# A change to a kernel

A Trainium2 kernel in raw Bass. Each change is traced through the code before it is run; then its result is given, and at the end why.

## The inputs

From the reference program:

~~~python
kernel_name = 'mk_macaron_d1_jaxref_r8_d968ab'
_drawn_inputs = setup_inputs
def setup_inputs(seed: int=0):
    np.random.seed(seed)
    _w = jnp.asarray
    def _L0_attn_setup():
        import jax, jax.numpy as jnp
        import numpy as np
        D_MODEL = 128
        N_HEADS = 4
        N_KV_HEADS = 2
        HEAD_DIM = D_MODEL // N_HEADS
        N_REP = N_HEADS // N_KV_HEADS
        EPS_RMS = 1e-06
        EPS_NORM = 1e-12
        def _rmsnorm(x, w):
            var = jnp.mean(jnp.square(x), axis=-1, keepdims=True)
            return x * jax.lax.rsqrt(var + EPS_RMS) * w
        def _l2norm(x):
            n = jnp.sqrt(jnp.sum(jnp.square(x), axis=-1, keepdims=True))
            return x / jnp.maximum(n, EPS_NORM)
        key = jax.random.key(seed)
        ks = jax.random.split(key, 8)
        B, L = (2, 512)
        s = 0.02
        return {'x': jax.random.normal(ks[0], (B, L, D_MODEL), dtype=jnp.float32), 'norm_w': jnp.ones((D_MODEL,), dtype=jnp.float32), 'Wq': jax.random.normal(ks[1], (D_MODEL, N_HEADS * HEAD_DIM), dtype=jnp.float32) * s, 'Wk': jax.random.normal(ks[2], (D_MODEL, N_KV_HEADS * HEAD_DIM), dtype=jnp.float32) * s, 'Wv': jax.random.normal(ks[3], (D_MODEL, N_KV_HEADS * HEAD_DIM), dtype=jnp.float32) * s, 'Wo': jax.random.normal(ks[4], (N_HEADS * HEAD_DIM, D_MODEL), dtype=jnp.float32) * s, 'gate': jnp.asarray(0.1, dtype=jnp.float32), 'log_temperature': jnp.asarray(np.log(10.0), dtype=jnp.float32)}
    _L0_attn_in = _L0_attn_setup()
    def _L0_ffn_setup():
        import jax, jax.numpy as jnp
        import numpy as np
        DIM = 128
        HIDDEN = 384
        SCALE = 1.0 / 127.0
        def _dequant(w_int, dtype):
            return w_int.astype(dtype) * jnp.asarray(SCALE, dtype)
        key = jax.random.key(seed)
        k_x, k_g, k_u, k_d = jax.random.split(key, 4)
        x = jax.random.normal(k_x, (4, 256, DIM), dtype=jnp.float32)
        w_gate = jax.random.randint(k_g, (HIDDEN, DIM), -127, 128, dtype=jnp.int32)
        w_up = jax.random.randint(k_u, (HIDDEN, DIM), -127, 128, dtype=jnp.int32)
        w_down = jax.random.randint(k_d, (DIM, HIDDEN), -127, 128, dtype=jnp.int32)
        return {'x': x, 'w_gate': w_gate, 'w_up': w_up, 'w_down': w_down}
    _L0_ffn_in = _L0_ffn_setup()
    _d = {'L0_attn_x': _L0_attn_in['x'], 'L0_attn_norm_w': _L0_attn_in['norm_w'], 'L0_attn_Wq': _L0_attn_in['Wq'], 'L0_attn_Wk': _L0_attn_in['Wk'], 'L0_attn_Wv': _L0_attn_in['Wv'], 'L0_attn_Wo': _L0_attn_in['Wo'], 'L0_attn_gate': _L0_attn_in['gate'], 'L0_attn_log_temperature': _L0_attn_in['log_temperature'], 'L0_ffn_w_gate': _L0_ffn_in['w_gate'], 'L0_ffn_w_up': _L0_ffn_in['w_up'], 'L0_ffn_w_down': _L0_ffn_in['w_down']}
    _x0 = _d['L0_attn_x']
    _d['L0_attn_x'] = jax.random.normal(jax.random.fold_in(jax.random.key(seed), 1), (8, 1024, 128), dtype=_x0.dtype)
    del _x0
    return _d
def setup_inputs(seed=0):
    import zlib
    import numpy as np
    out = dict(_drawn_inputs(seed))
    spreads = {'L0_attn_norm_w': (1.0, 0.6)}
    factors = {'L0_attn_Wq': 64.0, 'L0_attn_Wk': 64.0, 'L0_attn_Wv': 64.0, 'L0_attn_Wo': 64.0}
    for name, (base, spread) in spreads.items():
        noise = np.random.default_rng([zlib.crc32(name.encode()), seed]).standard_normal(out[name].shape)
        drawn = base * np.exp(spread * noise) if base else spread * noise
        out[name] = jnp.asarray(drawn.astype(out[name].dtype))
    for name, factor in factors.items():
        out[name] = (out[name] * factor).astype(out[name].dtype)
    return out
~~~

## The kernel

This version passes the check below.

~~~python
import concourse.bass as bass
from concourse import mybir
from contextlib import ExitStack
dt = mybir.dt
ALU = mybir.AluOpType
ACT = mybir.ActivationFunctionType
AXX = mybir.AxisListType.X
def macaron_kernel(nc, x, norm_w, wq, wk, wv, wo, gate, log_temp, w_gate, w_up, w_down, out):
    f32, f16, bf16, i32 = dt.float32, dt.float16, dt.bfloat16, dt.int32
    P = 128
    B, L, D = x.shape
    HID = w_gate.shape[0]
    NJ = HID // P
    DQ, DK = wq.shape[1], wk.shape[1]
    HD = 32
    NH, NKV = DQ // HD, DK // HD
    NQK = NH + NKV
    TPC = 4
    CH = TPC * P
    NT = B * L // P
    NC = NT // TPC
    TPB = L // P
    QCS = L // CH
    LN_EPS, RMS_EPS, L2_MIN = 1e-5, 1e-6, 1e-12
    QSCALE = 64.0
    MASKED = -3e38
    xt = x.rearrange("b l d -> (b l) d").rearrange("(t p) d -> p t d", p=P)
    ot = out.rearrange("b l d -> (b l) d").rearrange("(t p) d -> p t d", p=P)
    ctx = ExitStack()
    with ctx:
        def sb(name, shape, d=f32):
            return ctx.enter_context(nc.sbuf_tensor(name, shape, d))
        def sem(name):
            return ctx.enter_context(nc.semaphore(name))
        X = sb("X", [P, NT, D])
        ident16 = sb("ident16", [P, P], f16)
        ident32 = sb("ident32", [P, P])
        causal = sb("causal", [P, P], bf16)
        ones32 = sb("ones32", [P, HD])
        eps_ln = sb("eps_ln", [P, TPC])
        eps_rms = sb("eps_rms", [P, TPC])
        one = sb("one", [P, TPC])
        nhalf = sb("nhalf", [P, TPC * NQK])
        w_int = sb("w_int", [P, 3 * NJ, P], i32)
        w_flt = sb("w_flt", [P, 3 * NJ, P])
        w_nat = sb("w_nat", [P, 2, 3 * NJ, P], f16)
        WT = sb("WT", [P, 2, 3 * NJ, P], f16)
        qkvo = sb("qkvo", [P, DQ + 2 * DK + D])
        QKVO = sb("QKVO", [P, 2, DQ + 2 * DK + D], f16)
        NQKV = DQ + 2 * DK
        normw = sb("normw", [P, 1])
        colmax = sb("colmax", [P, 4])
        m4 = sb("m4", [4, 4])
        pw = sb("pw", [P, 4])
        ipw = sb("ipw", [P, 4])
        lomax = sb("lomax", [P, 1])
        lo1 = sb("lo1", [1, 1])
        loflag = sb("loflag", [1, 1], i32)
        k_silu = sb("k_silu", [P, 1])
        k_isilu = sb("k_isilu", [P, 1])
        k_ffn = sb("k_ffn", [P, 1])
        k_lim = sb("k_lim", [P, 1])
        k_exp = sb("k_exp", [P, 1])
        k_wo = sb("k_wo", [P, 1])
        gate_t = sb("gate_t", [P, 1])
        lt_t = sb("lt_t", [P, 1])
        bns = sb("bns", [P, TPC, 6])
        MV = [sb(f"MV{i}", [P, TPC, 2]) for i in range(2)]
        RS = [sb(f"RS{i}", [P, TPC]) for i in range(2)]
        XN = [sb(f"XN{i}", [P, TPC, P]) for i in range(2)]
        XS = [sb(f"XS{i}", [P, 2, TPC, P], f16) for i in range(2)]
        XT = [sb(f"XT{i}", [P, 2, CH], f16) for i in range(2)]
        SG = [sb(f"SG{i}", [P, CH]) for i in range(NJ)]
        H = [sb(f"H{i}", [P, CH]) for i in range(NJ)]
        HH = [sb(f"HH{i}", [P, NJ, CH], f16) for i in range(2)]
        HL = [sb(f"HL{i}", [P, NJ, CH], f16) for i in range(2)]
        rv = [sb(f"rv{i}", [P, TPC]) for i in range(2)]
        RMS = [sb(f"RMS{i}", [P, TPC]) for i in range(2)]
        A1 = [sb(f"A1{i}", [P, TPC]) for i in range(2)]
        B1 = [sb(f"B1{i}", [P, TPC]) for i in range(2)]
        SQ = sb("SQ", [P, TPC, NQK * HD])
        SS = [sb(f"SS{i}", [P, TPC, NQK]) for i in range(2)]
        R = [sb(f"R{i}", [P, TPC, NQK]) for i in range(2)]
        QN = [sb(f"QN{i}", [P, TPC, NQK, HD]) for i in range(2)]
        ST = [sb(f"ST{i}", [P, TPC, NQK, 4, HD], f16) for i in range(2)]
        QT = [sb(f"QT{i}", [P, NH, L], f16) for i in range(2)]
        KT = [sb(f"KT{i}", [P, NKV, L], f16) for i in range(2)]
        V = [sb(f"V{i}", [P, TPB, NQKV]) for i in range(2)]
        PT = [sb(f"PT{i}", [P, NH, CH]) for i in range(2)]
        PVS = sb("PVS", [P, 2, CH])
        RD = sb("RD", [P, CH])
        bridge = sb("bridge", [P, 1])
        ON = sb("ON", [P, CH])
        OH = sb("OH", [P, CH], f16)
        OL = sb("OL", [P, CH], f16)
        bank = [ctx.enter_context(nc.psum_tensor(f"bank{i}", [P, 2, CH], f32)) for i in range(4)]
        GU = bank[0:NJ]
        XP = bank[3][:, 0, :].bitcast(f16).rearrange("p (s n) -> p s n", s=2)
        DN = bank[3][:, 1, :].rearrange("p (t d) -> p t d", t=TPC)
        SP_ = bank[0:2]
        PVD = bank[2][:, :, :]
        MB = [bank[3][:, i, :] for i in range(2)]
        s_xl = [sem(f"s_xl{i}") for i in range(2)]
        s_xin = [sem(f"s_xin{i}") for i in range(2)]
        (s_w, s_wo_in, s_one, s_wready, s_wprep, s_wt, s_wpe, s_kact, s_const) = [sem("s_" + n) for n in (
            "w", "wo_in", "one", "wready", "wprep", "wt", "wpe", "kact", "const")]
        (s_stat, s_rstd, s_xn, s_xh, s_xp, s_xt, s_gu, s_silu, s_h, s_hh, s_hl, s_dn,
         s_res, s_out) = [sem("s_" + n) for n in (
            "stat", "rstd", "xn", "xh", "xp", "xt", "gu", "silu", "h", "hh", "hl", "dn",
            "res", "out")]
        (a_stat, a_rstd, a_coef, a_xn, a_y, a_xh, a_xl, a_sq, a_ss, a_r, a_qn, a_hi, a_h2, a_lo, a_full,
         a_free, a_cp, a_s, a_exp, a_pv, a_pvc, a_rd, a_on, a_oh, a_ol) = [sem("a_" + n) for n in (
            "stat", "rstd", "coef", "xn", "y", "xh", "xl", "sq", "ss", "r", "qn", "hi", "h2", "lo",
            "full", "free", "cp", "s", "exp", "pv", "pvc", "rd", "on", "oh", "ol")]
        block = ctx.enter_context(nc.Block())
        def drive(eng, step, n, head, tail):
            for i in range(head):
                step(i, i)
            with eng.Fori(0, (n - head - tail) // 2) as it:
                for u in range(2):
                    step(head + u, it * 2 + (head + u))
            for i in range(n - tail, n):
                step(i, i)
        def tiles(c):
            return X[:, bass.ds(c * TPC, TPC), :] if not isinstance(c, int) else \
                X[:, c * TPC:(c + 1) * TPC, :]
        def tile(c, t):
            if isinstance(c, int):
                return X[:, c * TPC + t, :]
            return X[:, bass.ds(c * TPC + t, 1), :].rearrange("p t d -> p (t d)")
        def ffn_x_lo(e, k, c, ph):
            e.wait_ge(s_xh, c + NC * ph + 1)
            e.tensor_tensor(XS[k % 2][:, 1, :, :], XN[k % 2][:, :, :], XS[k % 2][:, 0, :, :],
                            ALU.subtract).then_inc(s_xl[k % 2], 2)
        def ffn_dve(e, ph):
            def stats(k, c):
                if ph == 0:
                    e.wait_ge(s_xin[k % 2], (c - k % 2) * 8 + 16)
                g = c + NC * ph
                if k >= 1 or ph:
                    e.wait_ge(s_stat, 2 * g)
                for t in range(TPC):
                    i = e.bn_stats(bns[:, t, :], tile(c, t))
                i.then_inc(s_stat, 1)
            def aggregate(k, c):
                for t in range(TPC):
                    i = e.bn_aggr(MV[k % 2][:, t, :], bns[:, t, :])
                i.then_inc(s_stat, 1)
            def normalise(k, c):
                g = c + NC * ph
                e.wait_ge(s_rstd, 2 * g + 2)
                if k >= 2 or ph:
                    e.wait_ge(s_xl[k % 2], g - k % 2)
                for t in range(TPC):
                    i = e.tensor_scalar(XN[k % 2][:, t, :], tile(c, t), MV[k % 2][:, t, 0:1],
                                        RS[k % 2][:, t:t + 1], ALU.subtract, ALU.mult)
                i.then_inc(s_xn, 1)
            def hidden(k, c, j):
                n = (c + NC * ph) * NJ + j
                e.wait_ge(s_silu, n + 1)
                if k >= 1 or ph:
                    e.wait_ge(s_hh, n - NJ + 1)
                    e.wait_ge(s_hl, n - NJ + 1)
                e.scalar_tensor_tensor(H[j][:, :], SG[j][:, :], k_isilu[:, 0:1], GU[j][:, 1, :],
                                       ALU.mult, ALU.mult).then_inc(s_h, 1)
            def residual(k, c):
                e.wait_ge(s_dn, c + NC * ph + 1)
                e.scalar_tensor_tensor(tiles(c), DN, k_ffn[:, 0:1], tiles(c),
                                       ALU.mult, ALU.add).then_inc(s_res, 1)
            def step(k, c):
                if k + 3 < NC:
                    e.wait_ge(s_stat, 2 * (c + 3 + NC * ph) + 1)
                if k + 2 < NC:
                    normalise(k + 2, c + 2)
                if k + 3 < NC:
                    aggregate(k + 3, c + 3)
                hidden(k, c, 0)
                hidden(k, c, 1)
                if k + 2 < NC and k % 2:
                    ffn_x_lo(e, k + 2, c + 2, ph)
                hidden(k, c, 2)
                if k + 4 < NC:
                    stats(k + 4, c + 4)
                if k >= 1:
                    residual(k - 1, c - 1)
            for c in range(4):
                stats(c, c)
                if c < 3:
                    e.wait_ge(s_stat, 2 * (c + NC * ph) + 1)
                    aggregate(c, c)
                if c < 2:
                    normalise(c, c)
                if c == 1:
                    ffn_x_lo(e, c, c, ph)
            drive(e, step, NC, 4, 4)
            residual(NC - 1, NC - 1)
        def ffn_pool(e, ph):
            def rstd(k, c):
                g = c + NC * ph
                e.wait_ge(s_stat, 2 * g + 2)
                if k >= 2 or ph:
                    e.wait_ge(s_xn, g - 1)
                e.tensor_tensor(RS[k % 2][:, :], MV[k % 2][:, :, 1], eps_ln[:, :], ALU.add)\
                    .then_inc(s_rstd, 1)
                e.wait_ge(s_rstd, 2 * g + 1)
                e.tensor_tensor(RS[k % 2][:, :], RS[k % 2][:, :], nhalf[:, 0:TPC], ALU.pow)\
                    .then_inc(s_rstd, 1)
            def h_lo(k, c, j):
                n = (c + NC * ph) * NJ + j
                e.wait_ge(s_hh, n + 1)
                e.tensor_tensor(HL[k % 2][:, j, :], H[j][:, :], HH[k % 2][:, j, :],
                                ALU.subtract).then_inc(s_hl, 1)
            def step(k, c):
                if k >= 1:
                    h_lo(k - 1, c - 1, 1)
                    h_lo(k - 1, c - 1, 2)
                if k + 2 < NC and not k % 2:
                    ffn_x_lo(e, k + 2, c + 2, ph)
                if k + 3 < NC:
                    rstd(k + 3, c + 3)
                h_lo(k, c, 0)
            for c in range(3):
                rstd(c, c)
                if c == 0:
                    ffn_x_lo(e, c, c, ph)
            drive(e, step, NC, 4, 4)
            h_lo(NC - 1, NC - 1, 1)
            h_lo(NC - 1, NC - 1, 2)
        def ffn_act(e, ph):
            def x_hi(k, c):
                g = c + NC * ph
                e.wait_ge(s_xn, g + 1)
                if k >= 2 or ph:
                    e.wait_ge(s_xp, g - 1)
                e.activation(XS[k % 2][:, 0, :, :], XN[k % 2][:, :, :], ACT.Copy).then_inc(s_xh, 1)
            def xt_out(k, c):
                e.wait_ge(s_xp, c + NC * ph + 1)
                e.activation(XT[k % 2][:, :, :], XP, ACT.Copy).then_inc(s_xt, 1)
            def silu(k, c, j):
                n = (c + NC * ph) * NJ + j
                e.wait_ge(s_gu, n + 1)
                if k >= 1 or ph:
                    e.wait_ge(s_h, n - NJ + 1)
                e.activation(SG[j][:, :], GU[j][:, 0, :], ACT.Silu, scale=k_silu[:, 0:1])\
                    .then_inc(s_silu, 1)
            def h_hi(k, c, j):
                n = (c + NC * ph) * NJ + j
                e.wait_ge(s_h, n + 1)
                if j == 0 and (k >= 2 or ph):
                    e.wait_ge(s_dn, c + NC * ph - 1)
                e.activation(HH[k % 2][:, j, :], H[j][:, :], ACT.Copy)\
                    .then_inc(s_hh, 1)
            def step(k, c):
                if k >= 1:
                    h_hi(k - 1, c - 1, 2)
                silu(k, c, 0)
                if k + 2 < NC:
                    x_hi(k + 2, c + 2)
                silu(k, c, 1)
                if k + 1 < NC:
                    xt_out(k + 1, c + 1)
                h_hi(k, c, 0)
                silu(k, c, 2)
                h_hi(k, c, 1)
            for c in range(2):
                x_hi(c, c)
            xt_out(0, 0)
            drive(e, step, NC, 4, 4)
            h_hi(NC - 1, NC - 1, 2)
        def ffn_pe(e, ph, low):
            def x_t(k, c):
                g = c + NC * ph
                e.wait_ge(s_xl[k % 2], g - k % 2 + 2)
                if k >= 1 or ph:
                    e.wait_ge(s_xt, g)
                for part in range(2):
                    for t in range(TPC):
                        i = e.transpose(XP[:, part, t * P:(t + 1) * P], XS[k % 2][:, part, t, :],
                                        ident16[:, :])
                i.then_inc(s_xp, 1)
            def gate_up(k, c, j):
                n = (c + NC * ph) * NJ + j
                if j == 0:
                    e.wait_ge(s_xt, c + NC * ph + 1)
                if k >= 1 or ph:
                    e.wait_ge(s_h, n - NJ + 1)
                for w in range(2):
                    passes = [(0, 0), (0, 1)] + [(1, 0)] * low
                    for a, (wp, xp) in enumerate(passes):
                        i = e.matmul(GU[j][:, w, :], WT[:, wp, w * NJ + j, :], XT[k % 2][:, xp, :],
                                     start=a == 0, stop=a == len(passes) - 1)
                i.then_inc(s_gu, 1)
            def down(k, c):
                g = c + NC * ph
                e.wait_ge(s_hl, (g + 1) * NJ)
                if k >= 1 or ph:
                    e.wait_ge(s_res, g)
                for t in range(TPC):
                    passes = [(hp, wp, j) for hp, wp in [(0, 0), (1, 0)] + [(0, 1)] * low
                              for j in range(NJ)]
                    for a, (hp, wp, j) in enumerate(passes):
                        i = e.matmul(DN[:, t, :],
                                     (HH, HL)[hp][k % 2][:, j, t * P:(t + 1) * P],
                                     WT[:, wp, 2 * NJ + j, :], start=a == 0,
                                     stop=a == len(passes) - 1)
                i.then_inc(s_dn, 1)
            def step(k, c):
                for j in range(NJ):
                    gate_up(k, c, j)
                    if j == 0 and k + 1 < NC:
                        x_t(k + 1, c + 1)
                if k >= 1:
                    down(k - 1, c - 1)
            x_t(0, 0)
            drive(e, step, NC, 4, 4)
            down(NC - 1, NC - 1)
        groups = [(qc, i) for qc in range(QCS) for i in range(TPC * (qc + 1))]
        NG = len(groups)
        G0 = TPC
        USES = {0: [("x", 0), ("x", 1)], 1: [("qkv", 0, 0), ("qkv", 0, 1)],
                2: [("qkv", 1, 0), ("qkv", 1, 1)], 3: [("wo", 1)],
                7: [("t", 0, 0), ("t", 0, 1)], 8: [("t", 0, 2), ("wo", 0)],
                10: [("t", 1, 0), ("t", 1, 1)], 11: [("t", 1, 2)]}
        FIRST = [("x", 0), ("x", 1)] + [("qkv", h, c) for h in range(2) for c in range(2)] + \
                [("t", h, j) for h in range(2) for j in range(3)]
        def uses_in(k, g):
            return [u for u in USES.get(g, [])
                    if not (u[0] != "wo" and k == B - 1) and not (u == ("wo", 1) and k == 0)]
        seq = [(None, u) for u in FIRST] + [(k, u) for k in range(B) for g in range(NG)
                                            for u in uses_in(k, g)] + [(B, ("wo", 1))]
        reads = {a_cp: 0, a_free: 0}
        USE = {}
        for n, (k, u) in enumerate(seq):
            s = a_cp if u[0] == "qkv" else a_free
            reads[s] += 1
            USE[k, u] = (n, s, reads[s])
        PER = {a_cp: 4, a_free: 10, a_full: 14}
        def at_batch(s, k, b, v):
            return v if k is None or isinstance(b, int) else v + (b - k) * PER[s]
        def await_full(e, k, b, u):
            n = USE[k, u][0]
            e.wait_ge(a_full, at_batch(a_full, k, b, n + 1))
            return MB[n % 2]
        def await_read(e, k, b, u):
            n, s, v = USE[k, u]
            e.wait_ge(s, at_batch(s, k, b, v))
        def width(g):
            qc, i = groups[g]
            return CH - max(0, i - TPC * qc) * P
        def att_pe(e):
            def scores(k, b, g, hp):
                qc, i = groups[g]
                n = width(g)
                q0 = (qc + 1) * CH - n
                G = b * NG + g
                if k * NG + g >= 1:
                    e.wait_ge(a_exp, 2 * G + hp - 1)
                if hp == 0 and i == 0:
                    u = ("t", qc, 2)
                    await_read(e, *((k - 1, b - 1) if k else (None, None)), u)
                diag = i >= TPC * qc
                for h in range(2):
                    o = SP_[hp][:, h, 0:n]
                    i_ = e.matmul(o, KT[k % 2][:, hp, i * P:(i + 1) * P],
                                  QT[k % 2][:, 2 * hp + h, q0:q0 + n], start=True, stop=True)
                if diag:
                    for h in range(2):
                        i_ = e.matmul(SP_[hp][:, h, 0:P], ident16[:, :], causal[:, :], start=False,
                                      stop=True, skip_group_check=True)
                i_.then_inc(a_s, 1)
            def weigh(k, b, g):
                qc, i = groups[g]
                n = width(g)
                G = b * NG + g
                e.wait_ge(a_exp, 2 * G + 2)
                if i == 0 and k * QCS + qc >= 1:
                    e.wait_ge(a_pvc, b * QCS + qc)
                done = i >= TPC * qc
                for h in range(NH):
                    v0 = DQ + DK + HD * (h // 2)
                    e.matmul(PVD[HD * h:HD * h + HD, 0, CH - n:CH], V[k % 2][:, i, v0:v0 + HD],
                             PT[g % 2][:, h, 0:n], start=i == 0, stop=done, skip_group_check=True)
                for h in range(NH):
                    i_ = e.matmul(PVD[HD * h:HD * h + HD, 1, CH - n:CH], ones32[:, :],
                                  PT[g % 2][:, h, 0:n], start=i == 0, stop=done,
                                  skip_group_check=True)
                i_.then_inc(a_pv, 1)
            def use(k, b, u):
                rb = 0 if k is None else b + 1 if u[0] != "wo" else b - u[1]
                n = USE[k, u][0]
                q = n % 2
                if n >= 2:
                    pk, pu = seq[n - 2]
                    if k is None or isinstance(b, int):
                        await_read(e, pk, pk, pu)
                    else:
                        await_read(e, pk, b + (pk - k), pu)
                m16 = MB[q].bitcast(f16)
                if u[0] == "x":
                    half = u[1]
                    e.wait_ge(a_xl, rb * 2 + half + 1)
                    for part in range(2):
                        for t in range(TPC):
                            i_ = e.transpose(m16[:, (part * TPC + t) * P:(part * TPC + t + 1) * P],
                                             XS[half][:, part, t, :], ident16[:, :])
                elif u[0] == "qkv":
                    half = u[1]
                    await_read(e, k, b, ("x", half))
                    for t in range(2):
                        tt = 2 * u[2] + t
                        for a, (xp, wp) in enumerate([(0, 0), (1, 0), (0, 1)]):
                            i_ = e.matmul(MB[q][:, t * NQKV:(t + 1) * NQKV],
                                          XT[half][:, xp, tt * P:(tt + 1) * P],
                                          QKVO[:, wp, 0:NQKV], start=a == 0, stop=a == 2)
                elif u[0] == "t":
                    e.wait_ge(a_lo, rb * 2 + u[1] + 1)
                    e.wait_ge(a_h2, rb * 2 + u[1] + 1)
                    for h in range(2):
                        for t in range(TPC):
                            i_ = e.transpose(
                                m16[:, (h * TPC + t) * P:(h * TPC + t + 1) * P],
                                ST[u[1]][:, t, 2 * u[2] + h, :, :].rearrange("p s d -> p (s d)"),
                                ident16[:, :])
                else:
                    e.wait_ge(a_ol, rb * 2 + u[1] + 1)
                    for t in range(TPC):
                        for a, (o_, wp) in enumerate([(OH, 0), (OL, 0), (OH, 1)]):
                            i_ = e.matmul(MB[q][:, t * P:(t + 1) * P], o_[:, t * P:(t + 1) * P],
                                          QKVO[:, wp, NQKV:], start=a == 0, stop=a == 2)
                i_.then_inc(a_full, 1)
            for u in FIRST:
                use(None, None, u)
            scores(0, 0, 0, 0)
            scores(0, 0, 0, 1)
            def step(k, b):
                for g in range(NG):
                    if g + 1 < NG:
                        scores(k, b, g + 1, 0)
                        scores(k, b, g + 1, 1)
                    elif k + 1 < B:
                        scores(k + 1, b + 1, 0, 0)
                        scores(k + 1, b + 1, 0, 1)
                    weigh(k, b, g)
                    for u in uses_in(k, g):
                        use(k, b, u)
            drive(e, step, B, 1, 3)
            use(B, B, ("wo", 1))
        def att_act(e):
            def exps(k, b, g):
                n = width(g)
                G = b * NG + g
                for hp in range(2):
                    e.wait_ge(a_s, 2 * G + hp + 1)
                    if hp == 0 and k * NG + g >= 2:
                        e.wait_ge(a_pv, G - 1)
                    e.activation(PT[g % 2][:, 2 * hp:2 * hp + 2, 0:n], SP_[hp][:, :, 0:n], ACT.Exp,
                                 scale=k_exp[:, 0:1]).then_inc(a_exp, 1)
            def x_hi(m, half, k, b):
                e.wait_ge(a_xn, m + 1)
                if m is not half:
                    await_full(e, k, b, ("x", half))
                e.activation(XS[half][:, 0, :, :], XN[half][:, :, :], ACT.Copy).then_inc(a_xh, 1)
            def qkv_out(kk, m, k, b, half):
                for c in range(2):
                    src = await_full(e, k, b, ("qkv", half, c))
                    t0 = half * TPC + 2 * c
                    e.activation(V[kk % 2][:, t0:t0 + 2, :], src.rearrange("p (t n) -> p t n", t=2),
                                 ACT.Copy).then_inc(a_cp, 1)
                await_read(e, k, b, ("qkv", half, 1))
                t0 = half * TPC
                if not (isinstance(m, int) and m < 1):
                    e.wait_ge(a_ss, 2 * m - 1)
                e.activation(SQ[:, :, :], V[kk % 2][:, t0:t0 + TPC, 0:DQ + DK], ACT.Square)\
                    .then_inc(a_sq, 1)
            def stack_hi(m, half):
                e.wait_ge(a_qn, m + 1)
                e.activation(ST[half][:, :, :, 0, :], QN[half][:, :, :, :], ACT.Copy).then_inc(a_hi, 1)
            def o_hi(m):
                e.wait_ge(a_on, m + 1)
                e.activation(OH[:, :], ON[:, :], ACT.Copy).then_inc(a_oh, 1)
            def pv_out(m, G, first=False):
                e.wait_ge(a_pv, G)
                if not first:
                    e.wait_ge(a_on, m)
                e.activation(PVS[:, :, :], PVD, ACT.Copy).then_inc(a_pvc, 1)
            for half in range(2):
                x_hi(half, half, None, None)
            for half in range(2):
                qkv_out(0, half, None, None, half)
            for half in range(2):
                stack_hi(half, half)
            for half in range(2):
                x_hi(2 + half, half, None, None)
            exps(0, 0, 0)
            def step(k, b):
                m0 = 2 * (b + 1)
                for g in range(NG):
                    if g == 0 and k >= 1:
                        pv_out(b * 2 - 1, b * NG)
                    if g == G0:
                        pv_out(b * 2, b * NG + G0, k == 0)
                    if g + 1 < NG:
                        exps(k, b, g + 1)
                    elif k + 1 < B:
                        exps(k + 1, b + 1, 0)
                    if g == 2 and k >= 1:
                        o_hi(b * 2 - 1)
                    if g == 6:
                        o_hi(b * 2)
                    if k + 1 < B:
                        if g in (1, 2):
                            qkv_out(k + 1, m0 + (g == 2), k, b, int(g == 2))
                        if g in (5, 7):
                            stack_hi(m0 + (g == 7), int(g == 7))
                    if k + 2 < B and g in (9, 10):
                        x_hi(m0 + 2 + (g == 10), int(g == 10), k, b)
            drive(e, step, B, 1, 3)
            pv_out(B * 2 - 1, B * NG)
            o_hi(B * 2 - 1)
        def att_pool(e):
            def rstds(m, half):
                e.wait_ge(a_stat, 2 * m + 2)
                if not (isinstance(m, int) and m < 2):
                    e.wait_ge(a_y, m - 1)
                e.tensor_tensor(rv[half][:, :], MV[half][:, :, 1], eps_ln[:, :], ALU.add).then_inc(a_coef, 1)
                e.wait_ge(a_coef, 5 * m + 1)
                e.tensor_tensor(RMS[half][:, :], rv[half][:, :], eps_rms[:, :], ALU.mult).then_inc(a_coef, 1)
                e.wait_ge(a_coef, 5 * m + 2)
                e.tensor_tensor(RMS[half][:, :], RMS[half][:, :], MV[half][:, :, 1], ALU.add)
                e.tensor_tensor(rv[half][:, :], rv[half][:, :], nhalf[:, 0:TPC], ALU.pow).then_inc(a_coef, 1)
                e.wait_ge(a_coef, 5 * m + 3)
                e.tensor_tensor(RMS[half][:, :], RMS[half][:, :], nhalf[:, 0:TPC], ALU.pow).then_inc(a_rstd, 1)
                e.tensor_tensor(A1[half][:, :], rv[half][:, :], one[:, :], ALU.add).then_inc(a_coef, 1)
                e.tensor_tensor(B1[half][:, :], rv[half][:, :], MV[half][:, :, 0], ALU.mult).then_inc(a_coef, 1)
            def x_lo(m, half):
                e.wait_ge(a_xh, m + 1)
                e.tensor_tensor(XS[half][:, 1, :, :], XN[half][:, :, :], XS[half][:, 0, :, :],
                                ALU.subtract).then_inc(a_xl, 1)
            def norms(m, half):
                e.wait_ge(a_ss, 2 * m + 2)
                if not (isinstance(m, int) and m < 2):
                    e.wait_ge(a_qn, m - 1)
                e.tensor_tensor(R[half][:, :, :], SS[half][:, :, :],
                                nhalf[:, :].rearrange("p (t h) -> p t h", t=TPC), ALU.pow)\
                    .then_inc(a_r, 1)
            def stack_lo(m, half):
                e.wait_ge(a_hi, m + 1)
                e.tensor_tensor(ST[half][:, :, 0:NH, 2, :], QN[half][:, :, 0:NH, :],
                                ST[half][:, :, 0:NH, 0, :], ALU.subtract)
                e.tensor_tensor(ST[half][:, :, NH:NQK, 1, :], QN[half][:, :, NH:NQK, :],
                                ST[half][:, :, NH:NQK, 0, :], ALU.subtract).then_inc(a_lo, 1)
            def o_lo(m):
                e.wait_ge(a_oh, m + 1)
                e.tensor_tensor(OL[:, :], ON[:, :], OH[:, :], ALU.subtract).then_inc(a_ol, 1)
            for half in range(2):
                rstds(half, half)
                x_lo(half, half)
            norms(0, 0)
            norms(1, 1)
            stack_lo(0, 0)
            stack_lo(1, 1)
            for half in range(2):
                rstds(2 + half, half)
                x_lo(2 + half, half)
            def step(k, b):
                m0 = 2 * (b + 1)
                nxt = k + 1 < B
                if k >= 1:
                    o_lo(b * 2 - 1)
                if nxt:
                    norms(m0, 0)
                    norms(m0 + 1, 1)
                    stack_lo(m0, 0)
                o_lo(b * 2)
                if k + 2 < B:
                    rstds(m0 + 2, 0)
                if nxt:
                    stack_lo(m0 + 1, 1)
                if k + 2 < B:
                    rstds(m0 + 3, 1)
                    x_lo(m0 + 2, 0)
                    x_lo(m0 + 3, 1)
            drive(e, step, B, 1, 3)
            o_lo(B * 2 - 1)
        def att_dve(e):
            def stats(m, c, half):
                if not (isinstance(m, int) and m < 2):
                    e.wait_ge(a_coef, 5 * m - 5)
                if not (isinstance(m, int) and m < 1):
                    e.wait_ge(a_stat, 2 * m)
                for t in range(TPC):
                    i = e.bn_stats(bns[:, t, :], tile(c, t))
                i.then_inc(a_stat, 1)
                e.wait_ge(a_stat, 2 * m + 1)
                e.memset(bridge[:, :], 0.0)
                for t in range(TPC):
                    i = e.bn_aggr(MV[half][:, t, :], bns[:, t, :])
                i.then_inc(a_stat, 1)
            def normalise(m, c, half):
                e.wait_ge(a_rstd, m + 1)
                if not (isinstance(m, int) and m < 2):
                    e.wait_ge(a_xl, m - 1)
                for t in range(TPC):
                    i = e.tensor_scalar(XN[half][:, t, :], tile(c, t), MV[half][:, t, 0:1],
                                        RMS[half][:, t:t + 1], ALU.subtract, ALU.mult)
                i.then_inc(a_xn, 1)
            def add_norm(m, c, half):
                e.wait_ge(a_coef, 5 * m + 5)
                e.wait_ge(a_xn, m + 1)
                for t in range(TPC):
                    i = e.tensor_scalar(tile(c, t), tile(c, t), A1[half][:, t:t + 1], B1[half][:, t:t + 1],
                                        ALU.mult, ALU.subtract)
                i.then_inc(a_y, 1)
            def xt_out(k, b, half):
                src = await_full(e, k, b, ("x", half))
                e.tensor_copy(XT[half][:, :, :], src.bitcast(f16).rearrange("p (s n) -> p s n", s=2))\
                    .then_inc(a_free, 1)
            def sums(m, half):
                e.wait_ge(a_sq, m + 1)
                if not (isinstance(m, int) and m < 2):
                    e.wait_ge(a_r, m - 1)
                e.tensor_reduce(SS[half][:, :, :], SQ[:, :, :].rearrange("p t (h d) -> p t h d", d=HD),
                                AXX, ALU.add).then_inc(a_ss, 1)
                e.wait_ge(a_ss, 2 * m + 1)
                e.tensor_scalar(SS[half][:, :, :], SS[half][:, :, :], 1.0 / (QSCALE * QSCALE), k_lim[:, 0:1],
                                ALU.mult, ALU.max).then_inc(a_ss, 1)
            def unit(kk, m, half):
                e.wait_ge(a_r, m + 1)
                if not (isinstance(m, int) and m < 2):
                    e.wait_ge(a_lo, m - 1)
                t0 = half * TPC
                e.tensor_tensor(
                    QN[half][:, :, :, :],
                    V[kk % 2][:, t0:t0 + TPC, 0:DQ + DK].rearrange("p t (h d) -> p t h d", d=HD),
                    R[half][:, :, :].unsqueeze(3).to_broadcast([P, TPC, NQK, HD]), ALU.mult)\
                    .then_inc(a_qn, 1)
            def stack_hi2(m, half):
                e.wait_ge(a_hi, m + 1)
                e.tensor_copy(ST[half][:, :, 0:NH, 1, :], ST[half][:, :, 0:NH, 0, :])
                e.tensor_copy(ST[half][:, :, NH:NQK, 2, :], ST[half][:, :, NH:NQK, 0, :]).then_inc(a_h2, 1)
            def t_out(kk, k, b, half, j):
                src = await_full(e, k, b, ("t", half, j)).bitcast(f16)
                src = src.rearrange("p (h n) -> p h n", h=2)
                cols = slice(half * CH, half * CH + CH)
                dst = QT[kk % 2][:, 2 * j:2 * j + 2, cols] if j < 2 else KT[kk % 2][:, :, cols]
                e.tensor_copy(dst, src).then_inc(a_free, 1)
            def o_norm(m, first=False):
                e.wait_ge(a_pvc, m + 1)
                if not first:
                    e.wait_ge(a_ol, m)
                e.reciprocal(RD[:, :], PVS[:, 1, :]).then_inc(a_rd, 1)
                e.wait_ge(a_rd, m + 1)
                e.tensor_tensor(ON[:, :], PVS[:, 0, :], RD[:, :], ALU.mult).then_inc(a_on, 1)
            def wo_out(k, b, u, c):
                src = await_full(e, k, b, u).rearrange("p (t d) -> p t d", t=TPC)
                e.scalar_tensor_tensor(tiles(c), src, k_wo[:, 0:1], tiles(c), ALU.mult, ALU.add)\
                    .then_inc(a_free, 1)
            for half in range(2):
                stats(half, half, half)
                normalise(half, half, half)
                add_norm(half, half, half)
            for half in range(2):
                xt_out(None, None, half)
            sums(0, 0)
            sums(1, 1)
            for half in range(2):
                unit(0, half, half)
                stack_hi2(half, half)
                for j in range(3):
                    t_out(0, None, None, half, j)
            for half in range(2):
                stats(2 + half, 2 + half, half)
                normalise(2 + half, 2 + half, half)
                add_norm(2 + half, 2 + half, half)
            def step(k, b):
                m0 = (b + 1) * 2
                nxt = k + 1 < B
                if nxt:
                    xt_out(k, b, 0)
                    xt_out(k, b, 1)
                if k >= 1:
                    o_norm(b * 2 - 1)
                if nxt:
                    sums(m0, 0)
                    sums(m0 + 1, 1)
                if k >= 1:
                    wo_out(k, b, ("wo", 1), b * 2 - 1)
                if nxt:
                    unit(k + 1, m0, 0)
                o_norm(b * 2, k == 0)
                if nxt:
                    stack_hi2(m0, 0)
                    if k + 2 < B:
                        stats(m0 + 2, m0 + 2, 0)
                    unit(k + 1, m0 + 1, 1)
                    if k + 2 < B:
                        stats(m0 + 3, m0 + 3, 1)
                    stack_hi2(m0 + 1, 1)
                    for j in range(3):
                        t_out(k + 1, k, b, 0, j)
                    if k + 2 < B:
                        normalise(m0 + 2, m0 + 2, 0)
                wo_out(k, b, ("wo", 0), b * 2)
                if k + 2 < B:
                    normalise(m0 + 3, m0 + 3, 1)
                if nxt:
                    for j in range(3):
                        t_out(k + 1, k, b, 1, j)
                if k + 2 < B:
                    add_norm(m0 + 2, m0 + 2, 0)
                    add_norm(m0 + 3, m0 + 3, 1)
            drive(e, step, B, 1, 3)
            o_norm(B * 2 - 1)
            wo_out(B, B, ("wo", 1), B * 2 - 1)
        def at(v):
            return [[0, P], [1, 1]]
        @block.sync
        def _(e):
            e.dma_start(X[:, 0:TPC, :], xt[:, 0:TPC, :]).then_inc(s_xin[0], 16)
            e.dma_start(w_int[:, 0:NJ, :], w_gate.rearrange("(j p) d -> p j d", p=P)).then_inc(s_w, 16)
            e.dma_start(w_int[:, NJ:2 * NJ, :], w_up.rearrange("(j p) d -> p j d", p=P))\
                .then_inc(s_w, 16)
            e.dma_start(w_int[:, 2 * NJ:3 * NJ, :], w_down.rearrange("d (j p) -> d j p", p=P))\
                .then_inc(s_w, 16)
            e.dma_start(X[:, TPC:2 * TPC, :], xt[:, TPC:2 * TPC, :]).then_inc(s_xin[1], 16)
            for c in range(2, NC):
                e.wait_ge(s_xin[c % 2], (c // 2) * 16)
                e.dma_start(X[:, c * TPC:(c + 1) * TPC, :], xt[:, c * TPC:(c + 1) * TPC, :])\
                    .then_inc(s_xin[c % 2], 16)
            for c in range(NC):
                e.wait_ge(s_res, NC + c + 1)
                e.dma_start(ot[:, c * TPC:(c + 1) * TPC, :], X[:, c * TPC:(c + 1) * TPC, :])\
                    .then_inc(s_out, 16)
            e.wait_ge(s_out, NC * 16)
        @block.gpsimd
        def _(e):
            e.memset(ident16[:, :], 0.0)
            e.memset(ident32[:, :], 0.0)
            e.memset(causal[:, :], 0.0)
            e.memset(ones32[:, :], 1.0)
            e.memset(nhalf[:, :], -0.5)
            e.memset(eps_ln[:, :], LN_EPS)
            e.memset(eps_rms[:, :], RMS_EPS)
            e.memset(one[:, :], 1.0)
            e.memset(ST[0][:, :, :, 3, :], 0.0)
            e.memset(ST[1][:, :, :, 3, :], 0.0).then_inc(s_const, 1)
            e.wait_ge(s_const, 1)
            e.memset(ST[0][:, :, NH:NQK, 3, 0:1], 1.0)
            e.memset(ST[1][:, :, NH:NQK, 3, 0:1], 1.0)
            for m in (ident16, ident32):
                e.affine_select(out=m[:, :], in_=m[:, :], compare_op=ALU.not_equal, fill=1.0, base=0,
                                pattern=[[-1, P]], channel_multiplier=1)
            e.affine_select(out=causal[:, :], in_=causal[:, :], compare_op=ALU.is_ge, fill=MASKED,
                            base=0, pattern=[[1, P]], channel_multiplier=-1).then_inc(s_const, 1)
            ffn_pool(e, 0)
            att_pool(e)
            ffn_pool(e, 1)
        @block.scalar
        def _(e):
            e.dma_start(qkvo[:, 0:DQ], wq).then_inc(s_wo_in, 16)
            e.dma_start(qkvo[:, DQ:DQ + DK], wk).then_inc(s_wo_in, 16)
            e.dma_start(qkvo[:, DQ + DK:NQKV], wv).then_inc(s_wo_in, 16)
            e.dma_start(qkvo[:, NQKV:], wo).then_inc(s_wo_in, 16)
            e.dma_start(normw[:, :], norm_w.rearrange("(p a) -> p a", a=1)).then_inc(s_wo_in, 16)
            e.dma_start(gate_t[:, :], bass.AP(gate.tensor, 0, at(0))).then_inc(s_wo_in, 16)
            e.dma_start(lt_t[:, :], bass.AP(log_temp.tensor, 0, at(0))).then_inc(s_wo_in, 16)
            e.wait_ge(s_wo_in, 7 * 16)
            e.activation(k_exp[:, :], lt_t[:, :], ACT.Exp).then_inc(s_kact, 1)
            e.wait_ge(s_wready, 1)
            ffn_act(e, 0)
            att_act(e)
            ffn_act(e, 1)
        @block.vector
        def _(e):
            n = [0]
            def link(i):
                n[0] += 1
                i.then_inc(s_one, 1)
                e.wait_ge(s_one, n[0])
            e.wait_ge(s_w, 3 * 16)
            link(e.tensor_copy(w_flt[:, :, :], w_int[:, :, :]))
            e.tensor_reduce(colmax[:, 0:1], w_flt[:, 0:2 * NJ, :].rearrange("p a b -> p (a b)"), AXX,
                            ALU.max, apply_absolute_value=True)
            e.tensor_reduce(colmax[:, 1:2], w_flt[:, 2 * NJ:, :].rearrange("p a b -> p (a b)"), AXX,
                            ALU.max, apply_absolute_value=True)
            e.wait_ge(s_wo_in, 7 * 16)
            link(e.tensor_scalar(qkvo[:, 0:NQKV], qkvo[:, 0:NQKV], normw[:, 0:1], None, ALU.mult))
            e.tensor_reduce(colmax[:, 2:3], qkvo[:, 0:NQKV], AXX, ALU.max, apply_absolute_value=True)
            e.tensor_reduce(colmax[:, 3:4], qkvo[:, NQKV:], AXX, ALU.max, apply_absolute_value=True)\
                .then_inc(s_wprep, 1)
            e.wait_ge(s_wpe, 1)
            link(e.tensor_reduce(m4[:, 0:1], bank[0][0:4, 0, 0:P], AXX, ALU.max))
            link(e.tensor_scalar(m4[:, 1:2], m4[:, 0:1], 1e-30, None, ALU.max))
            link(e.tensor_scalar(m4[:, 2:3].bitcast(i32), m4[:, 1:2].bitcast(i32), 0x7f800000, None,
                                 ALU.bitwise_and))
            e.tensor_scalar(m4[:, 3:4], m4[:, 2:3], 2.0, None, ALU.mult).then_inc(s_wprep, 1)
            e.wait_ge(s_wpe, 2)
            link(e.tensor_copy(pw[:, :], bank[1][:, 0, 0:4]))
            link(e.tensor_scalar(ipw[:, :].bitcast(i32), pw[:, :].bitcast(i32), -1.0,
                                 float(0x7f000000), ALU.mult, ALU.add))
            link(e.tensor_scalar(w_flt[:, 0:2 * NJ, :], w_flt[:, 0:2 * NJ, :], ipw[:, 0:1], None,
                                 ALU.mult))
            link(e.tensor_scalar(w_flt[:, 2 * NJ:, :], w_flt[:, 2 * NJ:, :], ipw[:, 1:2], None,
                                 ALU.mult))
            link(e.tensor_copy(w_nat[:, 0, :, :], w_flt[:, :, :]))
            link(e.tensor_tensor(w_nat[:, 1, :, :], w_flt[:, :, :], w_nat[:, 0, :, :], ALU.subtract))
            e.tensor_reduce(lomax[:, :], w_nat[:, 1, :, :].rearrange("p a b -> p (a b)"), AXX,
                            ALU.max, apply_absolute_value=True).then_inc(s_wprep, 1)
            e.wait_ge(s_wpe, 3)
            link(e.tensor_reduce(lo1[:, :], bank[1][0:1, 1, 0:P], AXX, ALU.max))
            e.tensor_scalar(loflag[:, :], lo1[:, :], 0.0, None, ALU.is_gt).then_inc(s_wprep, 1)
            w16 = WT[:, :, :, :].rearrange("p s j n -> p (s j) n")
            for r in range(3):
                e.wait_ge(s_wpe, 4 + r)
                lo, hi = 8 * r, min(8 * r + 8, 6 * NJ)
                src = bank[2 + r // 2][:, r % 2, :].bitcast(f16).rearrange("p (j n) -> p j n", n=P)
                e.tensor_copy(w16[:, lo:hi, :], src[:, 0:hi - lo, :])
            link(e.tensor_scalar(qkvo[:, 0:NQKV], qkvo[:, 0:NQKV], ipw[:, 2:3], None, ALU.mult))
            link(e.tensor_scalar(qkvo[:, NQKV:], qkvo[:, NQKV:], ipw[:, 3:4], None, ALU.mult))
            link(e.tensor_copy(QKVO[:, 0, :], qkvo[:, :]))
            link(e.tensor_tensor(QKVO[:, 1, :], qkvo[:, :], QKVO[:, 0, :], ALU.subtract))
            link(e.tensor_scalar(k_silu[:, :], pw[:, 0:1], 1.0 / 127.0, None, ALU.mult))
            link(e.reciprocal(k_isilu[:, :], k_silu[:, :]))
            link(e.tensor_scalar(k_ffn[:, :], k_silu[:, :], k_silu[:, 0:1], 0.5 / 127.0, ALU.mult,
                                 ALU.mult))
            link(e.tensor_scalar(k_ffn[:, :], k_ffn[:, :], pw[:, 1:2], None, ALU.mult))
            link(e.tensor_scalar(k_lim[:, :], ipw[:, 2:3], ipw[:, 2:3], None, ALU.mult))
            link(e.tensor_scalar(k_lim[:, :], k_lim[:, :], (L2_MIN / QSCALE) ** 2, 1e-37, ALU.mult,
                                 ALU.max))
            link(e.tensor_scalar(k_wo[:, :], gate_t[:, :], pw[:, 2:3], pw[:, 3:4], ALU.mult, ALU.mult))
            e.wait_ge(s_kact, 1)
            e.tensor_scalar(k_exp[:, :], k_exp[:, :], 1.0 / (QSCALE * QSCALE), None, ALU.mult)\
                .then_inc(s_wready, 1)
            e.wait_ge(s_const, 2)
            ffn_dve(e, 0)
            att_dve(e)
            ffn_dve(e, 1)
        @block.tensor
        def _(e):
            e.wait_ge(s_const, 2)
            e.wait_ge(s_wprep, 1)
            e.matmul(bank[0][0:4, 0, 0:P], colmax[:, :], ident32[:, :], is_transpose=True,
                     start=True, stop=True).then_inc(s_wpe, 1)
            e.wait_ge(s_wprep, 2)
            e.matmul(bank[1][:, 0, 0:4], m4[:, 3:4].to_broadcast([4, P]), ident32[0:4, 0:4],
                     start=True, stop=True).then_inc(s_wpe, 1)
            e.wait_ge(s_wprep, 3)
            e.matmul(bank[1][0:1, 1, 0:P], lomax[:, :], ident32[:, :], is_transpose=True,
                     start=True, stop=True).then_inc(s_wpe, 1)
            blocks = [(s, j) for s in range(2) for j in range(3 * NJ)]
            for r in range(3):
                dst = bank[2 + r // 2][:, r % 2, :].bitcast(f16)
                for a, (s, j) in enumerate(blocks[8 * r:8 * r + 8]):
                    i = e.transpose(dst[:, a * P:(a + 1) * P], w_nat[:, s, j, :], ident16[:, :])
                i.then_inc(s_wpe, 1)
            e.wait_ge(s_wready, 1)
            low = e.value_load(loflag[0:1, 0:1], min_val=0, max_val=1)
            def ffn(ph):
                with e.If(low > 0):
                    ffn_pe(e, ph, 1)
                with e.Else():
                    ffn_pe(e, ph, 0)
            ffn(0)
            e.wait_ge(s_res, NC)
            att_pe(e)
            await_read(e, B, B, ("wo", 1))
            ffn(1)
_INS = ["L0_attn_x", "L0_attn_norm_w", "L0_attn_Wq", "L0_attn_Wk", "L0_attn_Wv", "L0_attn_Wo",
        "L0_attn_gate", "L0_attn_log_temperature", "L0_ffn_w_gate", "L0_ffn_w_up", "L0_ffn_w_down"]
def kernel(**inputs):
    import numpy as _np
    import concourse.bacc as _bacc
    from concourse.bass_utils import run_bass_kernel_spmd as _run
    nc = _bacc.Bacc("TRN2", target_bir_lowering=False, num_devices=1)
    arrays, args = {}, []
    for name in _INS:
        a = _np.ascontiguousarray(inputs[name])
        if a.ndim == 0:
            a = a.reshape(1)
        arrays[f"in_{name}"] = a
        args.append(nc.dram_tensor(f"in_{name}", a.shape, mybir.dt.from_np(a.dtype),
                                   kind="ExternalInput").ap())
    shape = arrays["in_L0_attn_x"].shape
    args.append(nc.dram_tensor("result", shape, mybir.dt.float32, kind="ExternalOutput").ap())
    macaron_kernel(nc, *args)
    r = _run(nc, [arrays], core_ids=[0])
    return r.results[0]["result"]
~~~

## The check

Each version is built for the chip and then run in the instruction-level simulator with its race detector on. The run must end, and the outputs must be finite and agree with the reference within bounds. A version can fail by a data race, a semaphore race, a deadlock, NaN or inf, wrong values, a read of memory that it has not written, or a refusal by the build. The simulator fills memory that was never written with NaN and refuses most reads of bytes that still belong to an earlier tile.

## Change 1, to the kernel above

~~~diff
--- before.py
+++ after.py
@@ -168,21 +168,21 @@
                 e.scalar_tensor_tensor(tiles(c), DN, k_ffn[:, 0:1], tiles(c),
                                        ALU.mult, ALU.add).then_inc(s_res, 1)
             def step(k, c):
+                hidden(k, c, 0)
+                if k >= 2:
+                    residual(k - 2, c - 2)
                 if k + 3 < NC:
                     e.wait_ge(s_stat, 2 * (c + 3 + NC * ph) + 1)
                 if k + 2 < NC:
                     normalise(k + 2, c + 2)
                 if k + 3 < NC:
                     aggregate(k + 3, c + 3)
-                hidden(k, c, 0)
+                if k + 1 < NC and not k % 2:
+                    ffn_x_lo(e, k + 1, c + 1, ph)
                 hidden(k, c, 1)
-                if k + 2 < NC and k % 2:
-                    ffn_x_lo(e, k + 2, c + 2, ph)
                 hidden(k, c, 2)
                 if k + 4 < NC:
                     stats(k + 4, c + 4)
-                if k >= 1:
-                    residual(k - 1, c - 1)
             for c in range(4):
                 stats(c, c)
                 if c < 3:
@@ -190,9 +190,8 @@
                     aggregate(c, c)
                 if c < 2:
                     normalise(c, c)
-                if c == 1:
-                    ffn_x_lo(e, c, c, ph)
             drive(e, step, NC, 4, 4)
+            residual(NC - 2, NC - 2)
             residual(NC - 1, NC - 1)
         def ffn_pool(e, ph):
             def rstd(k, c):
@@ -214,8 +213,8 @@
                 if k >= 1:
                     h_lo(k - 1, c - 1, 1)
                     h_lo(k - 1, c - 1, 2)
-                if k + 2 < NC and not k % 2:
-                    ffn_x_lo(e, k + 2, c + 2, ph)
+                if k + 1 < NC and k % 2:
+                    ffn_x_lo(e, k + 1, c + 1, ph)
                 if k + 3 < NC:
                     rstd(k + 3, c + 3)
                 h_lo(k, c, 0)
@@ -254,14 +253,14 @@
                 if k >= 1:
                     h_hi(k - 1, c - 1, 2)
                 silu(k, c, 0)
+                silu(k, c, 1)
+                h_hi(k, c, 0)
+                if k + 1 < NC:
+                    xt_out(k + 1, c + 1)
+                silu(k, c, 2)
+                h_hi(k, c, 1)
                 if k + 2 < NC:
                     x_hi(k + 2, c + 2)
-                silu(k, c, 1)
-                if k + 1 < NC:
-                    xt_out(k + 1, c + 1)
-                h_hi(k, c, 0)
-                silu(k, c, 2)
-                h_hi(k, c, 1)
             for c in range(2):
                 x_hi(c, c)
             xt_out(0, 0)
~~~

### Trace

1. The hunks, in order.
 - DVE `step`: `hidden(k, c, 0)` moves to the front. `residual(k - 2, c - 2)` for `k >= 2` replaces the trailing `residual(k - 1, c - 1)`. `ffn_x_lo` becomes chunk k+1 on even k (XN, XS, s_xh, s_xl).
 - DVE prologue: `ffn_x_lo` of chunk 1 goes. Epilogue: `residual(NC - 2, NC - 2)` is added (DN, X, s_dn, s_res).
 - Pool `step`: `ffn_x_lo` becomes chunk k+1 on odd k.
 - ACT `step`: `silu` 1 and `h_hi` 0 now precede `xt_out(k + 1)`; `x_hi(k + 2)` moves to the end.

2. Sizes. 8×1024 rows give NT = 64, NC = 16, NJ = 3. `drive(e, step, NC, 4, 4)` runs k = 0..3, then a loop of 4 trips with k = 4, 5 and c = 4..11, then k = 12..15. Parity of k equals parity of c throughout, so slots match in the loop.

3. Is each low half made exactly once? Pool makes chunk 0 in its prologue, then k = 1, 3, ..., 13 gives chunks 2, 4, ..., 14; k = 15 fails `k + 1 < NC`. DVE with k = 0, 2, ..., 14 gives 1, 3, ..., 15. All 16 are covered. Even chunks increment only s_xl[0] from Pool, odd ones only s_xl[1] from DVE. Each semaphore keeps one producing engine, ending at 16 in phase 0.

4. Do the s_xl waits still name the right chunk? `x_t` waits `g - k % 2 + 2`: chunk 1 needs 2, chunk 2 needs 4, chunk 9 needs 10, chunk 15 needs 16. `normalise` of chunk 2 needs s_xl[0] at 2, made by chunk 0; of chunk 3 needs s_xl[1] at 2, made by chunk 1 in DVE step 0, ahead of step 1. In phase 1, chunk 0 has g = 16 and needs 16, the total of phase 0. These counts agree.

5. Can XN or XS be overwritten too early, now that the low half is made one step later? `normalise(k + 2)` writes XN[k % 2], last read by x_hi and x_lo of chunk k. Its s_xl wait covers x_lo(k), which itself waited for x_hi(k) through `s_xh`. In a DVE step with even k, normalise fills slot k%2 while the new x_lo reads slot (k+1)%2, so the slots differ. x_hi(k+2) waits `s_xp` >= g - 1 = k + 1, which means chunk k is transposed; x_lo(k+2) waits for that x_hi. The DVE read of its own normalise output is ordered through s_xn, ACT and s_xh.

6. Could the removed prologue x_lo(1) leave somebody waiting? PE issues `x_t(0, 0)`, gate_up(0,0), x_t(1). Chunk 1's low half comes in DVE step 0 after hidden(0,0), normalise(2) and aggregate(3). hidden(0,0) needs silu(0,0), which needs gate_up(0,0), issued before x_t(1). normalise(2) needs rstd(2) from the Pool prologue, whose inputs are aggregate(2) and s_xn >= 1, both in the DVE prologue. x_hi(1) is in the ACT prologue. Step 0 proceeds.

7. Is there a cycle in a middle trip, k = 6?
 - PE issues gate_up(6,0) and needs xt_out(6), in ACT step 5. x_t(7) needs DVE x_lo(7), which follows hidden(6,0), residual(4), normalise(8), aggregate(9).
 - residual(4) needs down(4), at the end of PE step 5. normalise(8) needs rstd(8) from Pool step 5, and chunk 6's low half, also Pool step 5. x_lo(7) needs x_hi(7), at the end of ACT step 5.
 - ACT then has silu(6,1), which needs gate_up(6,1), behind x_t(7) on PE; none of x_t(7)'s inputs needs silu(6,1).
 - `h_hi(6,0)` needs hidden(6,0) and s_dn >= 5, again down(4).
 - xt_out(7), silu(6,2), h_hi(6,1), x_hi(8) follow work already issued.
 No backward edge appears.

8. For k = 7, Pool first runs h_lo(6,1) and h_lo(6,2). The latter needs h_hi(6,2), first in ACT step 7, fed by hidden(6,2). Then x_lo(8) needs x_hi(8), end of ACT step 6. PE x_t(8) follows. Pool rstd(10) needs aggregate(10), in DVE step 7 before hidden(7,1), and normalise(8), a step earlier. hidden(7,1) needs h_lo(6,1), already ahead on Pool. This closes too.

9. Does the delayed residual starve or overwrite DN? down(k-1), in PE step k, waits `s_res` >= k - 1, that is residuals 0..k-2. residual(k-2) sits in DVE step k after hidden(k,0), and gate_up(k,0) precedes down(k-1). First: down(1) in step 2 waits 1, from residual(0) in DVE step 2. Last: down(14) in step 15 waits 14, from residual(13) in step 15; down(15) after the loop waits 15, from the added residual(14). residual(15) then sees s_dn 16. s_res reaches 16 in phase 0 and 32 in phase 1, in chunk order, matching the output DMA's `NC + c + 1`. DN stays untouched until its reader has finished, so PE and DVE do not meet in that bank.

10. The statistics chain: `e.wait_ge(s_stat, 2 * (c + 3 + NC * ph) + 1)` still precedes aggregate(k+3), and stats(k+4) still waits for the aggregate. MV[(k+3)%2] was last read by normalise(k+1) one DVE step earlier and by rstd(k+1), whose s_rstd that normalise awaited. DVE is strict FIFO per the Trainium skill's ScalarE and PSUM pages. Moving hidden ahead of that wait removes no wait.

11. XT and GU on ACT: xt_out(k+1) writes the slot gate_up(k-1) read. Its s_xp wait is met by x_t(k+1), after gate_up(k-1) in PE order; the Trainium skill's TensorE page says matmuls complete in program order. silu(k,1) moved ahead still waits s_gu and s_h. The s_silu and s_hh sequences remain (k,0), (k,1), (k,2). HH reuse keeps its s_dn wait.

12. Phase ends: att DVE rewrites XN, MV and bns after residual(15), whose s_dn 16 implies all low halves, transposes and h_lo work. ACT's first attention write to XS follows its xt_out(15), which awaited the final x_t. Phase 1's hidden(0,0) coming first waits for silu(0,0), hence for PE's fresh gate_up, whose inputs are made from the XN that DVE produced in its prologue.

13. Every changed wait is met by work issued independently of it, and counts match at first, middle and last trips. The riskiest new access is DVE's x_lo(k+1) just before x_t(k+1); its `s_xh` wait and the s_xl wait on PE close it. The forecast is a pass.

Verdict before the run: it passes the check (chance of passing: 94 in 100).

### Result

The version passed the check.

## Why change 1 passed

A near version deadlocked:

~~~text
DeadlockException: Deadlock detected!
simulate(): machine quiescent with 14 timeline(s) still parked — deadlock:
  Core 0: DVE waits for ACT, ACT waits for PE, PE waits for DVE.
  The program has branches, so an instruction said to be still to come may never run.
  Core 0: DVE is stuck at I-2354 (TensorScalarPtr, kernel.py:164): s_silu (Sem120) is 1 and must be >= 2. ACT I-870 (Activation, kernel.py:243) would add 1, but ACT is stuck at it; 58 more instructions would add to it.
  Core 0: ACT is stuck at I-870 (Activation, kernel.py:243): s_gu (Sem119) is 1 and must be
~~~

From that version to this one:

~~~diff
--- before.py
+++ after.py
@@ -178,7 +178,7 @@
                 if k + 3 < NC:
                     aggregate(k + 3, c + 3)
-                hidden(k, c, 1)
                 if k + 1 < NC and not k % 2:
                     ffn_x_lo(e, k + 1, c + 1, ph)
+                hidden(k, c, 1)
                 hidden(k, c, 2)
                 if k + 4 < NC:
~~~

The tight place is the low half of the next odd chunk. PE issues `gate_up(k, c, 0)`, then `x_t(k + 1, c + 1)`, then `gate_up(k, c, 1)`. `x_t` waits on `e.wait_ge(s_xl[k % 2], g - k % 2 + 2)`, and for an odd chunk only DVE raises that semaphore. The near version put `hidden(k, c, 1)` before `ffn_x_lo(e, k + 1, c + 1, ph)`; this one puts it after.

The message matches the near order at chunk 0. DVE needs `s_silu` at 2, which is `hidden(0, 0, 1)`. ACT's `silu(0, 0, 1)` would add it but waits on `s_gu`, so it needs `gate_up(0, 0, 1)`. The message ends before naming PE's instruction; it is likely in `x_t(1, 1)`, waiting for `s_xl[1]` to reach 2 from the low half queued behind DVE's stuck instruction.

In the passing version DVE needs only `hidden(0, 0, 0)`, `normalise(2, 2)`, `aggregate(3, 3)` and ACT's prologue `x_hi(1, 1)` first. None needs `gate_up(0, 0, 1)`. On odd k Pool makes the low half after `h_lo(k - 1, c - 1, 2)`, which needs only the previous chunk. The rule comes from the code: in-order queues must not place a producer behind a wait that needs its consumer.

On a chip. No chip run of this version is shown, and a pass in the simulator leaves that open.

The trace in hindsight. The forecast was right. Step 7 decided it: for k = 6 it lists what precedes the low half on DVE and finds that "none of x_t(7)'s inputs needs silu(6,1)". Step 6 does the same for chunk 1, the place where the near version stopped, and step 8 covers odd k. Step 13 names the right access but credits `s_xh` and `s_xl`, which order the data; freedom from the cycle comes from the place before `hidden(k, c, 1)`.

Step 10 is false in its source: "strict FIFO per the Trainium skill's ScalarE and PSUM pages". The PSUM page states it, as does the TensorE page; the ScalarE page does not.

The recounted waits hold: `s_xl` ends at 16 in phase 0, and `down(15)` waits for 15 residuals. The result settles the doubts about cycles and XN or XS reuse for the simulator only.

To carry over. When a producer moves between engines or later within a software-pipelined step, list every wait ahead of it on its queue and check that none needs work that its consumer's engine issues after the consumer, for both parities and the first trip.
